# Vector-engine body of the edge pipeline: the place of the edge one-hot build within a step, and the waits around it

A Trainium2 kernel in raw Bass, reviewed for correctness before it was run.

## The reference

~~~python
import numpy as np
import jax
import jax.numpy as jnp
def _softmax(x, axis=-1):
    return jax.nn.softmax(x, axis=axis)
def _gelu(x):
    return jax.nn.gelu(x, approximate=True)
def _silu(x):
    return jax.nn.silu(x)
def _sigmoid(x):
    return jax.nn.sigmoid(x)
def _layernorm(x, axis=-1, eps=1e-05):
    m = jnp.mean(x, axis=axis, keepdims=True)
    v = jnp.var(x, axis=axis, keepdims=True)
    return (x - m) / jnp.sqrt(v + eps)
def _scatter_add(tgt, idx, src, axis=0):
    return tgt.at[idx].add(src)
def _segment_sum(src, seg, n):
    return jax.ops.segment_sum(src, seg, n)
kernel_name = 'mk_gnn_preln_d1_gnn_r8_2a8192'
def setup_inputs(seed: int=0):
    np.random.seed(seed)
    _w = jnp.asarray
    def _rec_inputs():
        import jax
        import jax.numpy as jnp
        _gk = jax.random.key(seed)
        x = -0.0003713 + 1 * jax.random.normal(jax.random.fold_in(_gk, 1), (12500, 256), jnp.float32)
        src = jax.random.randint(jax.random.fold_in(_gk, 2), (200000,), 0, 12500, jnp.int32)
        dst = jax.random.randint(jax.random.fold_in(_gk, 3), (200000,), 0, 12500, jnp.int32)
        _o = jnp.argsort(dst, stable=True)
        src = src[_o]
        dst = dst[_o]
        edge_attr_32 = 0.000216709 + 1.00012 * jax.random.normal(jax.random.fold_in(_gk, 11), (200000, 32), jnp.float32)
        return (x, src, dst, edge_attr_32)
    x, src, dst, edge_attr_32 = _rec_inputs()
    def _L0_gnn_setup():
        import jax, jax.numpy as jnp
        import numpy as np
        N, E, D, H, C = (6250, 100000, 256, 4, 64)
        def _gat_layer(h_in, W, a_s, a_d, b, src, dst, n):
            Hh, Cc = a_s.shape
            h = (h_in @ W).reshape(n, Hh, Cc)
            alpha_s = jnp.sum(h * a_s, axis=-1)
            alpha_d = jnp.sum(h * a_d, axis=-1)
            e = jax.nn.leaky_relu(alpha_s[src] + alpha_d[dst], 0.2)
            m = jax.lax.stop_gradient(jax.ops.segment_max(e, dst, num_segments=n))
            ex = jnp.exp(e - m[dst])
            alpha = ex / jax.ops.segment_sum(ex, dst, num_segments=n)[dst]
            out = jax.ops.segment_sum(h[src] * alpha[:, :, None], dst, num_segments=n)
            return out.reshape(n, Hh * Cc) + b
        key = jax.random.key(seed)
        ks = jax.random.split(key, 12)
        x = jax.random.normal(ks[0], (N, D), dtype=jnp.float32)
        src = jax.random.randint(ks[1], (E,), 0, N, dtype=jnp.int32)
        dst = jax.random.randint(ks[2], (E,), 0, N, dtype=jnp.int32)
        dst = jnp.where(dst == src, (dst + 1) % N, dst)
        edge_index = jnp.stack([src, dst], axis=0)
        edge_attr = jax.random.normal(ks[3], (E, 32), dtype=jnp.float32)
        s = 1.0 / np.sqrt(D)
        sc = 1.0 / np.sqrt(C)
        return {'x': x, 'edge_index': edge_index, 'edge_attr': edge_attr, 'W0': jax.random.normal(ks[4], (D, H * C), dtype=jnp.float32) * s, 'a_src0': jax.random.normal(ks[5], (H, C), dtype=jnp.float32) * sc, 'a_dst0': jax.random.normal(ks[6], (H, C), dtype=jnp.float32) * sc, 'b0': jnp.zeros((H * C,), dtype=jnp.float32), 'W1': jax.random.normal(ks[7], (H * C, H * C), dtype=jnp.float32) * s, 'a_src1': jax.random.normal(ks[8], (H, C), dtype=jnp.float32) * sc, 'a_dst1': jax.random.normal(ks[9], (H, C), dtype=jnp.float32) * sc, 'b1': jnp.zeros((H * C,), dtype=jnp.float32)}
    _L0_gnn_all = _L0_gnn_setup()
    _L0_gnn_in = {k: v for k, v in _L0_gnn_all.items() if k in ('W0', 'a_src0', 'a_dst0', 'b0', 'W1', 'a_src1', 'a_dst1', 'b1')}
    del _L0_gnn_all
    return {'x': x, 'src': src, 'dst': dst, 'edge_attr_32': edge_attr_32, 'L0_gnn_W0': _L0_gnn_in['W0'], 'L0_gnn_a_src0': _L0_gnn_in['a_src0'], 'L0_gnn_a_dst0': _L0_gnn_in['a_dst0'], 'L0_gnn_b0': _L0_gnn_in['b0'], 'L0_gnn_W1': _L0_gnn_in['W1'], 'L0_gnn_a_src1': _L0_gnn_in['a_src1'], 'L0_gnn_a_dst1': _L0_gnn_in['a_dst1'], 'L0_gnn_b1': _L0_gnn_in['b1']}
def reference(x, src, dst, edge_attr_32, L0_gnn_W0, L0_gnn_a_src0, L0_gnn_a_dst0, L0_gnn_b0, L0_gnn_W1, L0_gnn_a_src1, L0_gnn_a_dst1, L0_gnn_b1):
    import jax
    import jax.numpy as jnp
    def _L0_gnn_ref(x, edge_index, edge_attr, W0, a_src0, a_dst0, b0, W1, a_src1, a_dst1, b1):
        import jax, jax.numpy as jnp
        import numpy as np
        N, E, D, H, C = (6250, 100000, 256, 4, 64)
        def _gat_layer(h_in, W, a_s, a_d, b, src, dst, n):
            Hh, Cc = a_s.shape
            h = (h_in @ W).reshape(n, Hh, Cc)
            alpha_s = jnp.sum(h * a_s, axis=-1)
            alpha_d = jnp.sum(h * a_d, axis=-1)
            e = jax.nn.leaky_relu(alpha_s[src] + alpha_d[dst], 0.2)
            m = jax.lax.stop_gradient(jax.ops.segment_max(e, dst, num_segments=n))
            ex = jnp.exp(e - m[dst])
            alpha = ex / jax.ops.segment_sum(ex, dst, num_segments=n)[dst]
            out = jax.ops.segment_sum(h[src] * alpha[:, :, None], dst, num_segments=n)
            return out.reshape(n, Hh * Cc) + b
        n = x.shape[0]
        loops = jnp.arange(n, dtype=edge_index.dtype)
        src = jnp.concatenate([edge_index[0], loops])
        dst = jnp.concatenate([edge_index[1], loops])
        h = jax.nn.gelu(_gat_layer(x, W0, a_src0, a_dst0, b0, src, dst, n), approximate=False)
        h = jax.nn.gelu(_gat_layer(h, W1, a_src1, a_dst1, b1, src, dst, n), approximate=False)
        return h
    edge_index = jnp.stack([src, dst])
    h = jnp.maximum(_layernorm(x, axis=-1), 0.0)
    x = x + _L0_gnn_ref(h, edge_index, edge_attr_32, L0_gnn_W0, L0_gnn_a_src0, L0_gnn_a_dst0, L0_gnn_b0, L0_gnn_W1, L0_gnn_a_src1, L0_gnn_a_dst1, L0_gnn_b1)
    return x
_drawn_inputs = setup_inputs
def setup_inputs(seed=0):
    import zlib
    import numpy as np
    out = dict(_drawn_inputs(seed))
    spreads = {'L0_gnn_b0': (0.0, 0.1), 'L0_gnn_b1': (0.0, 0.1)}
    factors = {'L0_gnn_a_src0': 5.079,
     'L0_gnn_a_dst0': 8.0,
     'L0_gnn_a_src1': 8.0,
     'L0_gnn_a_dst1': 22.601}
    for name, (base, spread) in spreads.items():
        noise = np.random.default_rng([zlib.crc32(name.encode()), seed]).standard_normal(out[name].shape)
        drawn = base * np.exp(spread * noise) if base else spread * noise
        out[name] = jnp.asarray(drawn.astype(out[name].dtype))
    for name, factor in factors.items():
        out[name] = (out[name] * factor).astype(out[name].dtype)
    return out
~~~

## The kernel before

This version passed the check below.

Parts that the change does not touch are left out, as marked.

~~~python
from contextlib import ExitStack
import concourse.bass as bass
from concourse import mybir
ALU = mybir.AluOpType
ACT = mybir.ActivationFunctionType
AX = mybir.AxisListType
F32 = mybir.dt.float32
BF16 = mybir.dt.bfloat16
I32 = mybir.dt.int32
I16 = mybir.dt.int16
P = 128
BIG = 1.0e30
def wide(ap, axis, n):
    shape = list(ap.shape)
    return ap.unsqueeze(axis).broadcast_to(shape[:axis] + [n] + shape[axis:])
def two_layer_graph_attention(nc, x, src, dst, edge_attr, W0, a_src0, a_dst0, b0, W1, a_src1, a_dst1, b1, out):
    N, D = x.shape
    E = src.shape[0]
    H, C = a_src0.shape
    HC = H * C
    HW = C + 2
    ROW = H * HW
    KC = D // P
    SLOTS = 14
    CH = SLOTS * P
    CHUNKS = -(-E // CH)
    FULL = E // CH
    TAIL = E - FULL * CH
    NB = 4
    STEPS = -(-(CHUNKS + N // P) // (2 * NB)) * (2 * NB)
    HALF_STEPS = STEPS // 2
    CAP = 20000.0
    LEAST = 1.0e-30
    PARTS = [(0, 4), (4, 7), (7, 10), (10, SLOTS)]
    DVE_PARTS = 3
    QUARTERS = 4
    assert CHUNKS == FULL + 1 and CHUNKS % NB == 0 and CHUNKS < P and D == HC and KC == 2 and N < CAP
    GROUP = 4
    GROUPS = N // (GROUP * P)
    REST = N - GROUPS * GROUP * P
    XB = 4
    TURNS = GROUPS // XB
    assert GROUPS % XB == 0 and P < REST <= 2 * P
    with ExitStack() as ctx:
        def sb(name, shape, dt=F32):
            return ctx.enter_context(nc.sbuf_tensor(name, shape, dt))
        def sem(name):
            return ctx.enter_context(nc.semaphore(name))
        def dram(name, shape, dt):
            return nc.dram_tensor(name, shape, dt, kind="Internal").ap()
        table = [dram("table0", [N, ROW], F32), dram("table1", [N, ROW], F32)]
        E_DST, E_FIRST, E_LAST, E_TURN, E_SRC = range(5)
        edges = dram("edges", [CHUNKS + 1, P, 5 * SLOTS], F32)
        dst_row = dram("dst_row", [CHUNKS + 1, CH], I16)
        M_A, M_B, M_X, M_Y = range(4)
        marks = dram("marks", [CHUNKS + 1, 4 * P], F32)
        bank = [ctx.enter_context(nc.psum_tensor(f"bank{i}", [P, 512], F32)) for i in range(8)]
# ... lines 58 to 63 left out
        G = [rows_all[:, u] for u in range(NB)]
        G4 = [g.rearrange("p t (h c) -> p t h c", h=H) for g in G]
        CR = CHUNKS + 1
# ... lines 67 to 103 left out
        F_BASE, F_HEIR, F_CHUNK = range(3)
        field = sb("field", [HALF_STEPS, 3, 2])
        steps = sb("steps", [P, 3, 2 * STEPS])
        T_CHUNK, T_BASE = range(2)
# ... lines 108 to 129 left out
        SQ = 32
        QUADS = P // SQ
# ... lines 132 to 135 left out
        PITCH = SLOTS + 1
# ... lines 137 to 141 left out
        RP = P + 3
# ... lines 143 to 199 left out
        step_sems = ("dloc_ready adT_ready turn_ready node_ready onehotT_ready part0_ready rest_ready part1_ready parts_ready ad_done "
                     "value_ready ahead_ready behind_ready run_ready onehot_ready rowT_done prior_ready a_ready b_ready carry_ready "
                     "carryT_done of_node_ready known_ready reach_ready reached_ready max_ready pre_ready logit_ready fall_ready "
                     "w_ready wcol_ready wmax_ready act_weighted sum_done weight1_ready weightr_ready mmax_ready absent_ready emax_ready total_max_ready "
                     "self_z_ready old_z_ready max_z_ready node_l_ready node_d_ready no_old_ready old_max_ready least_max_ready share_ready old_part_ready own_part_ready "
                     "total_ready weight_ready inv_ready summed_ready mean_ready heir_ready old_done "
                     "act_ready actT_done actT_copied row_done row_copied y_ready").split()
        s = {n: sem(n) for n in step_sems}
        s["weighted"] = [sem(f"weighted{k}") for k in range(DVE_PARTS)]
        for n in "edge_landed mark_landed self_landed x2_landed landed".split():
            s[n] = [sem(f"{n}{u}") for u in range(NB)]
        s["dst_landed"] = [sem(f"dst_landed{k}") for k in range(2)]
# ... lines 212 to 224 left out
        class Step:
# ... lines 226 to 231 left out
            def done(self, back):
# ... lines 233 to 236 left out
                return self.counts[at]
            def landed(self, each):
                return self.i * each + each
        ROLES = 5
# ... lines 241 to 256 left out
        CONSTS, ALL_CONSTS = 9, 17
        PIECE = 320
        PIECES = P * 5 * SLOTS // PIECE
        STORES = PIECES + 5
        assert PIECES * PIECE == P * 5 * SLOTS
        WHOLE, LAST = [P] * GROUP, [P, REST - P]
# ... lines 263 to 339 left out
        def _(pool):
# ... lines 341 to 419 left out
            for L in range(2):
# ... lines 421 to 426 left out
                with nc.gpsimd.Fori(0, rounds_ + 1) as r:
                    counts = {}
                    for u in range(NB):
                        t = Step(pool, L, r, rounds_, u, counts)
                        pool.wait_ge(s["sum_done"], t.done(3))
                        pool.wait_ge(s["edge_landed"][u], t.landed(16))
                        nc.gpsimd.sem_inc(gathers_begun, 1)
                        index = edge[u][:, E_SRC, :].bitcast(I32)
                        for j in range(SLOTS):
                            nc.gpsimd.indirect_dma_start(
                                out=G[u][:, j, :], out_offset=None, in_=table[L][0:N, :],
                                in_offset=bass.IndirectOffsetOnAxis(ap=index[:, j:j + 1], axis=0)).then_inc(s["landed"][u], 16)
        @block.scalar
        def _(act):
# ... lines 441 to 524 left out
            def store(t):
# ... lines 526 to 533 left out
                else:
# ... lines 535 to 537 left out
                    act.dma_start(out[bass.ds(base, P), :], y_out[t.half][:]).then_inc(stored, 16)
            def act_body(stored_, finished, weighed, landed, known_):
                if weighed:
                    exponentials(weighed)
# ... lines 542 to 553 left out
        def _(dve):
# ... lines 555 to 668 left out
                    copy_tile(g, t)
            dve.wait_ge(w_landed[0], 16)
            dve.wait_ge(a_landed[0], 32)
            for a in range(2):
                logit_columns(0, a).then_inc(w_ext_ready, 1)
            stats_group(Group(0, 0))
            scales_group(Group(0, 0))
            count_up()
            LIST = TURNS - 4
            with nc.vector.Fori(0, LIST) as i:
                for j in range(XB):
                    between(Group(i, j), Group(i, j + 1))
            between(Group(LIST, 0), Group(LIST, 1))
            find_gaps()
            between(Group(LIST, 1), Group(LIST, 2))
            find_windows()
            between(Group(LIST, 2), Group(LIST, 3))
            find_chunks()
            between(Group(LIST, 3), Group(LIST, 4))
            find_places()
            between(Group(LIST + 1, 0), Group(LIST + 1, 1))
            find_nths()
            between(Group(LIST + 1, 1), Group(LIST + 1, 2))
            find_ends()
            between(Group(LIST + 1, 2), Group(LIST + 1, 3))
            find_bases()
            between(Group(LIST + 1, 3), Group(LIST + 1, 4))
            fill_fields()
            between(Group(LIST + 2, 0), Group(LIST + 2, 1))
            count_rounds()
            dve.wait_ge(w_landed[1], 16)
            dve.wait_ge(a_landed[1], 32)
            between(Group(LIST + 2, 1), Group(LIST + 2, 2))
            logit_columns(1, 0)
            between(Group(LIST + 2, 2), Group(LIST + 2, 3))
            logit_columns(1, 1)
            between(Group(LIST + 2, 3), Group(LIST + 2, 4))
            head_columns(1)
            between(Group(LIST + 3, 0), Group(LIST + 3, 1))
            spread_steps(0)
            between(Group(LIST + 3, 1), Group(LIST + 3, 2))
            spread_steps(1)
            between(Group(LIST + 3, 2), Group(LIST + 3, 3))
            link(spread_integers(0))
            between(Group(LIST + 3, 3), Group(LIST + 3, 4))
            spread_integers(1).then_inc(steps_ready, 1)
            for t in range(len(LAST)):
                copy_tile(Group(TURNS, 0), t)
            dve.wait_ge(bias_landed, 32)
            dve.wait_ge(hnT_copied[1], GROUPS * GROUP // 2 + 1 + 1)
            nc.vector.tensor_copy(numbers, iota_f[:]).then_inc(numbers_ready, 1)
            dve.wait_ge(numbers_ready, 1)
            def logits_of(u):
                return self_row[u][:].rearrange("p (h c) -> p c h", h=H)[:, C:HW, :]
            def one_hots_of_nodes(t):
                dve.wait_ge(s["edge_landed"][t.u], t.landed(16))
                nc.vector.tensor_scalar(node[:], node_f[:], steps[:, F_BASE, bass.ds(t.k, 1)], None, ALU.add).then_inc(s["node_ready"], 1)
                nc.vector.tensor_copy(turn[:, 0:H * PITCH].rearrange("p (h t) -> p h t", t=PITCH)[:, :, 1:SLOTS],
                                      wide(edge[t.u][:, E_TURN, 1:SLOTS], 1, H)).then_inc(s["turn_ready"], 1)
                dve.wait_ge(s["carry_ready"], t.done(1))
                nc.vector.tensor_copy(runs[:, 0:1], runs[:, P:P + 1]).then_inc(s["prior_ready"], 1)
                dve.wait_ge(s["dst_landed"][t.half], (t.i * 2 + t.u // 2) * 16 + 16)
                dve.wait_ge(s["node_ready"], t.done(0))
                flat = onehotT[t.half][:].rearrange("d t e -> d (t e)")
                for n in range(QUARTERS):
                    of = slice(n * CH // QUARTERS, (n + 1) * CH // QUARTERS)
                    last = nc.vector.tensor_scalar(flat[:, of], dst_b[t.half][:, of], node[:, 0:1], None, ALU.is_equal)
                last.then_inc(s["onehotT_ready"], 1)
            def logit_parts(t):
                of = logits_of(t.u)
                dve.wait_ge(s["self_landed"][t.u], t.landed(16))
                nc.vector.tensor_copy(part[0], wide(of, 1, QUADS)).then_inc(s["part0_ready"], 1)
                dve.wait_ge(s["part0_ready"], t.done(0))
                nc.vector.tensor_tensor(logit_r[:], of, part[0][:, 0], ALU.subtract).then_inc(s["rest_ready"], 1)
                dve.wait_ge(s["rest_ready"], t.done(0))
                nc.vector.tensor_copy(part[1], wide(logit_r[:], 1, QUADS)).then_inc(s["part1_ready"], 1)
                dve.wait_ge(s["part1_ready"], t.done(0))
                nc.vector.tensor_tensor(part[2], wide(logit_r[:], 1, QUADS), part[1], ALU.subtract).then_inc(s["parts_ready"], 1)
            def weigh(t, nth):
                t0, t1 = PARTS[nth]
                if nth == 0:
                    dve.wait_ge(s["wcol_ready"], t.done(0))
                    nc.vector.tensor_tensor(G4[t.u][:, :, :, C + 1].rearrange("p t h -> p h t"), edge_w.rearrange("p (t h) -> p h t", h=H),
                                            value[:, 1, :, 0:SLOTS], ALU.mult).then_inc(s["wmax_ready"], 1)
                rows = G[t.u][:, t0:t1, :].rearrange("p t (h c) -> p (t h) c", h=H)
                nc.vector.tensor_tensor(rows[:, :, 0:C], rows[:, :, 0:C], wide(edge_w[:, t0 * H:t1 * H], 2, C), ALU.mult
                                        ).then_inc(s["weighted"][nth], 1)
            def take_values(t):
                dve.wait_ge(s["landed"][t.u], t.landed(16 * SLOTS))
                nc.vector.tensor_copy(value[:, 0, :, 0:SLOTS], G4[t.u][:, :, :, C].rearrange("p t h -> p h t")).then_inc(s["value_ready"], 1)
            def scan_runs(t):
                flat = value[:, 0].rearrange("p h t -> p (h t)")
                size = H * PITCH
                dve.wait_ge(s["value_ready"], t.done(0))
                nc.vector.tensor_tensor_scan(ahead[:].rearrange("p h t -> p (h t)"), turn[:, 0:size], flat, 0.0, ALU.add, ALU.max
                                             ).then_inc(s["ahead_ready"], 1)
                nc.vector.tensor_tensor_scan(behind[:].rearrange("p h t -> p (h t)")[:, ::-1], turn[:, 1:size + 1][:, ::-1], flat[:, ::-1],
                                             0.0, ALU.add, ALU.max).then_inc(s["behind_ready"], 1)
            def one_hots_of_edges(t):
                nc.vector.tensor_scalar(dloc[:], edge[t.u][:, E_DST, :], steps[:, F_BASE, bass.ds(t.k, 1)], None, ALU.subtract
                                        ).then_inc(s["dloc_ready"], 1)
                dve.wait_ge(s["dloc_ready"], t.done(0))
                nc.vector.tensor_tensor(onehot[t.half][:], wide(numbers, 1, SLOTS), wide(dloc[:], 2, P), ALU.is_equal
                                        ).then_inc(s["onehot_ready"], 1)
            def run_maxima(t):
                dve.wait_ge(s["behind_ready"], t.done(0))
                nc.vector.tensor_tensor(run_max[:], ahead[:], behind[:], ALU.max).then_inc(s["run_ready"], 1)
            def scan_partitions(t):
                dve.wait_ge(s["mark_landed"][t.u], t.landed(16))
                dve.wait_ge(s["rowT_done"], t.done(0))
                nc.vector.tensor_tensor_scan(runs[:, 1:P + 1], mark[t.u][:, M_A, :], bank[1][0:H, 0:P], runs[:, 0:1], ALU.add, ALU.max
                                             ).then_inc(s["a_ready"], 1)
                nc.vector.tensor_tensor_scan(runs[:, RP - 1:RP - 1 + P][:, ::-1], mark[t.u][:, M_B, ::-1], bank[1][0:H, P:2 * P][:, ::-1],
                                             -BIG, ALU.add, ALU.max).then_inc(s["b_ready"], 1)
                dve.wait_ge(s["b_ready"], t.done(0))
                nc.vector.tensor_tensor(carry[:], runs[:].rearrange("h (k g) -> h k g", k=2)[:, :, 0:P], mark[t.u][:, M_X:M_Y + 1, :], ALU.add
                                        ).then_inc(s["carry_ready"], 1)
            def node_shares(t):
                S = bank[3 + t.half][:, 0:ROW].rearrange("p (h c) -> p h c", h=H)
                own = logits_of(t.u)
                old = bank[5][:, 0:ROW].rearrange("p (h c) -> p h c", h=H)
                dve.wait_ge(s["old_done"], t.done(0))
                nc.vector.tensor_scalar(no_old[:], old[:, :, C], 0.0, -BIG, ALU.is_le, ALU.mult).then_inc(s["no_old_ready"], 1)
                dve.wait_ge(s["sum_done"], t.done(0))
                nc.vector.tensor_scalar(weight_1[:], S[:, :, C], LEAST, None, ALU.max).then_inc(s["weight1_ready"], 1)
                dve.wait_ge(s["no_old_ready"], t.done(0))
                nc.vector.tensor_tensor(old_max[:], old[:, :, C + 1], no_old[:], ALU.add).then_inc(s["old_max_ready"], 1)
                dve.wait_ge(s["weight1_ready"], t.done(0))
                nc.vector.reciprocal(weight_r[:], weight_1[:]).then_inc(s["weightr_ready"], 1)
                nc.vector.tensor_scalar(absent[:], S[:, :, C], LEAST, -BIG, ALU.is_lt, ALU.mult).then_inc(s["absent_ready"], 1)
                dve.wait_ge(s["weightr_ready"], t.done(0))
                nc.vector.tensor_tensor(mean_max[:], S[:, :, C + 1], weight_r[:], ALU.mult).then_inc(s["mmax_ready"], 1)
                dve.wait_ge(s["old_max_ready"], t.done(0))
                nc.vector.tensor_tensor(least_max[:], old_max[:], own[:, 0], ALU.max).then_inc(s["least_max_ready"], 1)
                dve.wait_ge(s["mmax_ready"], t.done(0))
                nc.vector.tensor_tensor(edge_max[:], mean_max[:], absent[:], ALU.add).then_inc(s["emax_ready"], 1)
                nc.vector.tensor_tensor(node_z[:, 0], own[:, 0], own[:, 1], ALU.add).then_inc(s["self_z_ready"], 1)
                dve.wait_ge(s["emax_ready"], t.done(0))
                nc.vector.tensor_tensor(total[:, :, C + 1], edge_max[:], least_max[:], ALU.max).then_inc(s["total_max_ready"], 1)
                nc.vector.tensor_tensor(node_z[:, 1], old_max[:], own[:, 1], ALU.add).then_inc(s["old_z_ready"], 1)
                dve.wait_ge(s["total_max_ready"], t.done(0))
                nc.vector.tensor_tensor(node_z[:, 2], total[:, :, C + 1], own[:, 1], ALU.add).then_inc(s["max_z_ready"], 1)
                dve.wait_ge(s["max_z_ready"], t.done(0))
                nc.vector.scalar_tensor_tensor(out=node_l[:], in0=node_z[:], scalar=0.2, in1=node_z[:], op0=ALU.mult, op1=ALU.max
                                               ).then_inc(s["node_l_ready"], 1)
                dve.wait_ge(s["node_l_ready"], t.done(0))
                nc.vector.tensor_tensor(node_d[:], node_l[:, 0:2], node_l[:, 2:3].broadcast_to([P, 2, H]), ALU.subtract).then_inc(s["node_d_ready"], 1)
            def logits_of_edges(t):
                dve.wait_ge(s["ad_done"], t.done(0))
                nc.vector.transpose(node_logit[:], bank[0][:, 0:SLOTS * SQ]).then_inc(s["adT_ready"], 1)
                dve.wait_ge(s["adT_ready"], t.done(0))
                nc.vector.tensor_reduce(of_node[:].rearrange("p k h t -> p (k h) t"),
                                        node_logit[:].rearrange("p (t c) -> p t c", c=SQ)[:, :, 0:6 * H].rearrange("p t (q a) -> p a t q", a=2 * H),
                                        AX.X, ALU.add).then_inc(s["of_node_ready"], 1)
                dve.wait_ge(s["of_node_ready"], t.done(0))
                nc.vector.tensor_tensor(known[:], run_max[:, :, 0:SLOTS], of_node[:, 0], ALU.max).then_inc(s["known_ready"], 1)
            def falls(t):
                dve.wait_ge(s["carryT_done"], t.done(0))
                nc.vector.tensor_tensor(reach[:], wide(edge[t.u][:, E_FIRST:E_LAST + 1, :], 2, H),
                                        wide(carries.rearrange("p (k h) -> p k h", k=2), 3, SLOTS), ALU.add
                                        ).then_inc(s["reach_ready"], 1)
                dve.wait_ge(s["reach_ready"], t.done(0))
                nc.vector.tensor_tensor(reached[:], reach[:, 0], reach[:, 1], ALU.max).then_inc(s["reached_ready"], 1)
                dve.wait_ge(s["reached_ready"], t.done(0))
                nc.vector.tensor_tensor(value[:, 1, :, 0:SLOTS], reached[:], known[:], ALU.max).then_inc(s["max_ready"], 1)
                dve.wait_ge(s["max_ready"], t.done(0))
                nc.vector.tensor_tensor(pre[:], value[:, :, :, 0:SLOTS], wide(of_node[:, 1], 1, 2), ALU.add).then_inc(s["pre_ready"], 1)
                dve.wait_ge(s["pre_ready"], t.done(0))
                nc.vector.scalar_tensor_tensor(out=logit[:], in0=pre[:], scalar=0.2, in1=pre[:], op0=ALU.mult, op1=ALU.max
                                               ).then_inc(s["logit_ready"], 1)
                dve.wait_ge(s["logit_ready"], t.done(0))
                nc.vector.tensor_tensor(fall[:], logit[:, 0], logit[:, 1], ALU.subtract).then_inc(s["fall_ready"], 1)
            def node_totals(t):
                S = bank[3 + t.half][:, 0:ROW].rearrange("p (h c) -> p h c", h=H)
                dve.wait_ge(s["old_part_ready"], t.done(0))
                nc.vector.tensor_tensor(total[:, :, 0:C + 1], old_part[:], S[:, :, 0:C + 1], ALU.add).then_inc(s["total_ready"], 1)
                nc.vector.tensor_scalar(heir[:], iota_f[:], steps[:, F_HEIR, bass.ds(t.k, 1)], node_f[:, 0:1], ALU.add, ALU.is_equal).then_inc(s["heir_ready"], 1)
            def node_means(t):
                dve.wait_ge(s["total_ready"], t.done(0))
                nc.vector.tensor_tensor(weight[:], total[:, :, C], share[:, 0], ALU.add).then_inc(s["weight_ready"], 1)
                dve.wait_ge(s["own_part_ready"], t.done(0))
                nc.vector.tensor_tensor(summed[:], total[:, :, 0:C], own_part[:], ALU.add).then_inc(s["summed_ready"], 1)
                dve.wait_ge(s["weight_ready"], t.done(0))
                nc.vector.reciprocal(inv[:], weight[:]).then_inc(s["inv_ready"], 1)
                dve.wait_ge(s["inv_ready"], t.done(0))
                dve.wait_ge(s["act_ready"], t.done(1))
                for h in range(H):
                    last = nc.vector.scalar_tensor_tensor(out=mean_o[:, h * C:(h + 1) * C], in0=summed[:, h, :], scalar=inv[:, h:h + 1],
                                                          in1=bias[:, t.L, h * C:(h + 1) * C], op0=ALU.mult, op1=ALU.add)
                last.then_inc(s["mean_ready"], 1)
            def residual(t):
                if t.L == 1:
                    dve.wait_ge(s["x2_landed"][t.u], t.r * 16 + (t.at // NB) * 16 + 16)
                    dve.wait_ge(s["act_ready"], t.done(0))
                    dve.wait_ge(stored, t.k * 16)
                    nc.vector.tensor_tensor(y_out[t.half][:], act_p, x_row[t.u][:], ALU.add).then_inc(s["y_ready"], 1)
            def dve_body(stored_, finished, weighed, landed, known_):
                if weighed:
                    falls(weighed)
                if landed:
                    take_values(landed)
                    scan_runs(landed)
                    run_maxima(landed)
                if weighed:
                    for nth in range(DVE_PARTS):
                        weigh(weighed, nth)
                if landed:
                    scan_partitions(landed)
                if finished:
                    node_shares(finished)
                if landed:
                    one_hots_of_edges(landed)
                    logits_of_edges(landed)
                if finished:
                    node_totals(finished)
                    node_means(finished)
                if known_:
                    one_hots_of_nodes(known_)
                    logit_parts(known_)
                if finished:
                    residual(finished)
            pipeline(nc.vector, dve_body)
        @block.tensor
        def _(pe):
            pe.wait_ge(const_ready, CONSTS)
            def spread_fields():
                pe.wait_ge(fields_ready, 1)
                for f in range(3):
                    for j in range(2):
                        at = (f % 2) * STEPS + j * HALF_STEPS
                        last = nc.tensor.matmul(bank[7 * (1 - f // 2)][:, at:at + HALF_STEPS], field[:, f, j:j + 1].broadcast_to([HALF_STEPS, P]),
                                                ident[0:HALF_STEPS, 0:HALF_STEPS], start=True, stop=True)
                last.then_inc(fields_done, 1)
            def transpose_tile(g, t):
                k, r = t % 2, g.sizes[t]
                pe.wait_ge(hnT_copied[k], g.n * GROUP + g.b * GROUP // 2 + t // 2 + 1)
                pe.wait_ge(normed[g.b], g.n * GROUP + t + 1 + 1)
                for j in range(KC):
                    last = nc.tensor.transpose(bank[1 + k][:, j * P:j * P + r], hn[g.b][0:r, t, j * P:(j + 1) * P], ident[0:r, 0:r])
                last.then_inc(hnT_done[k], 1)
            def tile_rows(g, t):
                k, r = t % 2, g.sizes[t]
                if g.b == 0:
                    pe.wait_ge(rows_copied[1], g.n * GROUP + 1)
                else:
                    pe.wait_ge(rows_copied[0], g.n * GROUP + t + 1 + 1)
                pe.wait_ge(hnT_copied[k], g.n * GROUP + g.b * GROUP // 2 + t // 2 + 1 + 1)
                for j in range(KC):
                    last = nc.tensor.matmul(bank[3 + t][0:r, 0:ROW], hnT[k][:, j, 0:r], w_ext[:, 0, j, :],
                                            start=(j == 0), stop=(j == KC - 1))
                last.then_inc(rows_done[k], 1)
            def dense_group(g, after):
                for t in range(len(g.sizes)):
                    if t + 1 < len(g.sizes):
                        transpose_tile(g, t + 1)
                    elif after:
                        transpose_tile(after, 0)
                    tile_rows(g, t)
            transpose_tile(Group(0, 0), 0)
            pe.wait_ge(base_ready, 1)
            nc.tensor.matmul(bank[0][:, 0:CR], ones[0:1, :], base_f[:], start=True, stop=True).then_inc(bases_done, 1)
            pe.wait_ge(columns_ready, 1)
            pe.wait_ge(w_ext_ready, 2)
            with nc.tensor.Fori(0, TURNS - 1) as i:
                for j in range(XB):
                    dense_group(Group(i, j), Group(i, j + 1))
            spread_fields()
            for j in range(XB):
                dense_group(Group(TURNS - 1, j), Group(TURNS - 1, j + 1))
            dense_group(Group(TURNS, 0), None)
            pe.wait_ge(rows_copied[0], GROUPS // 2 * GROUP + len(LAST) + 1)
            pe.wait_ge(rows_copied[1], GROUPS // 2 * GROUP + 1)
            pe.wait_ge(steps_ready, 1)
            def logits_to_edges(t):
                pe.wait_ge(s["parts_ready"], t.done(0))
                of = onehotT[t.half][:].rearrange("d t (q i) -> d q t i", q=QUADS)
                for q in range(QUADS):
                    last = nc.tensor.matmul(bank[0][:, 0:SLOTS * SQ], logit_p[:, q * P:(q + 1) * P], of[:, q], start=(q == 0), stop=(q == QUADS - 1))
                last.then_inc(s["ad_done"], 1)
            def ends_to_rows(t):
                pe.wait_ge(s["behind_ready"], t.done(0))
                nc.tensor.transpose(bank[1][0:H, 0:P], ahead[:, :, SLOTS - 1], ident[:])
                nc.tensor.transpose(bank[1][0:H, P:2 * P], behind[:, :, 0], ident[:]).then_inc(s["rowT_done"], 1)
            def carries_back(t):
                pe.wait_ge(s["carry_ready"], t.done(0))
                nc.tensor.sem_inc(carries_begun, 1)
                nc.tensor.transpose(carries[:, 0:H], carry[:, 0, :], ident[0:H, 0:H])
                nc.tensor.transpose(carries[:, H:2 * H], carry[:, 1, :], ident[0:H, 0:H]).then_inc(s["carryT_done"], 1)
            def sum_up(t, part):
                t0, t1 = PARTS[part]
                pe.wait_ge(s["act_weighted"] if part == DVE_PARTS else s["weighted"][part], t.done(0))
                for j in range(t0, t1):
                    last = nc.tensor.matmul(bank[3 + t.half][:, 0:ROW], onehot[t.half][:, j, :], G[t.u][:, j, :],
                                            start=(j == 0), stop=(j == SLOTS - 1))
                if part == DVE_PARTS:
                    last.then_inc(s["sum_done"], 1)
            def hand_over(t):
                pe.wait_ge(s["heir_ready"], t.done(1))
                nc.tensor.matmul(bank[5][:, 0:ROW], heir[:], total[:].rearrange("p h c -> p (h c)"), start=True, stop=True
                                 ).then_inc(s["old_done"], 1)
            def transpose_act(t):
                if t.L == 0:
                    pe.wait_ge(s["act_ready"], t.done(0))
                    for j in range(KC):
                        last = nc.tensor.transpose(bank[6][:, j * P:(j + 1) * P], act_o[t.half][:, j * P:(j + 1) * P], ident[:])
                    last.then_inc(s["actT_done"], 1)
            def next_rows(t):
                if t.L == 0:
                    pe.wait_ge(s["actT_copied"], t.done(0))
                    for j in range(KC):
                        last = nc.tensor.matmul(bank[7][:, 0:ROW], act_oT[:, j, :], w_ext[:, 1, j, :],
                                                start=(j == 0), stop=(j == KC - 1))
                    last.then_inc(s["row_done"], 1)
            def pe_body(stored_, finished, weighed, landed, known_):
                if stored_:
                    transpose_act(stored_)
                if landed:
                    ends_to_rows(landed)
                if finished:
                    hand_over(finished)
                if weighed:
                    sum_up(weighed, 0)
                if stored_:
                    next_rows(stored_)
                if weighed:
                    sum_up(weighed, 1)
                if landed:
                    carries_back(landed)
                if weighed:
                    sum_up(weighed, 2)
                    sum_up(weighed, 3)
                if known_:
                    logits_to_edges(known_)
            pipeline(nc.tensor, pe_body)
_INS = ["x", "src", "dst", "edge_attr_32", "L0_gnn_W0", "L0_gnn_a_src0", "L0_gnn_a_dst0", "L0_gnn_b0",
        "L0_gnn_W1", "L0_gnn_a_src1", "L0_gnn_a_dst1", "L0_gnn_b1"]
_OUTS = [((12500, 256), "float32")]
def kernel(**inputs):
    import numpy as _np
    import concourse.bacc as _bacc
    from concourse import mybir as _mybir
    from concourse.bass_utils import run_bass_kernel_spmd as _run
    nc = _bacc.Bacc("TRN2", target_bir_lowering=False, num_devices=1)
    arrays, args = {}, []
    for name in _INS:
        a = _np.ascontiguousarray(inputs[name])
        arrays[f"in_{name}_dram"] = a
        args.append(nc.dram_tensor(f"in_{name}_dram", a.shape, _mybir.dt.from_np(a.dtype), kind="ExternalInput").ap())
    for i, (shape, dtype) in enumerate(_OUTS):
        dt = _mybir.dt.from_np(_np.dtype(dtype))
        args.append(nc.dram_tensor(f"out_{i}_dram", shape, dt, kind="ExternalOutput").ap())
    two_layer_graph_attention(nc, *args)
    r = _run(nc, [arrays], core_ids=[0])
    got = tuple(r.results[0][f"out_{i}_dram"] for i in range(len(_OUTS)))
    return got[0]
~~~

## The change

The change builds the one-hot matrix of the landed step's edges earlier in the Vector engine's body, right after `falls(weighed)`. Vector work that depends on neither the gathered rows nor the new weights then fills the time in which ScalarE computes the exponentials and the gathers finish. The old position got its protection of `onehot[half]` from the `sum_done` wait in `node_shares`, so the new position carries its own wait, `landed.done(2)`. Values and buffers are meant to stay the same.

~~~diff
--- before.py
+++ after.py
@@ -865,8 +865,10 @@
             def dve_body(stored_, finished, weighed, landed, known_):
                 if weighed:
                     falls(weighed)
                 if landed:
+                    dve.wait_ge(s["sum_done"], landed.done(2))
+                    one_hots_of_edges(landed)
                     take_values(landed)
                     scan_runs(landed)
                     run_maxima(landed)
                 if weighed:
@@ -876,9 +878,8 @@
                     scan_partitions(landed)
                 if finished:
                     node_shares(finished)
                 if landed:
-                    one_hots_of_edges(landed)
                     logits_of_edges(landed)
                 if finished:
                     node_totals(finished)
                     node_means(finished)
~~~

## The check

The check is the build for the chip, then a run in the instruction-level simulator with its race detector on. The run must end, and the outputs must be finite and agree with the reference within bounds. The ways it can end:

A. it passes
B. a data race: two accesses to the same memory (SBUF, PSUM or DRAM) that nothing orders, a PSUM bank conflict among them
C. a semaphore race: a wait that different increments can meet, or an increment or clear that is not ordered with a wait and can change what the wait sees
D. deadlock or hang: instructions wait on each other for ever, whether the build finds the cycle, the simulator stops, or the run times out
E. NaN or inf turns up in an output or on the way
F. wrong values: finite, but they differ from the reference by more than the check allows
G. a read of memory that was never written or still holds another tile's data, or an access out of bounds
H. the build refuses the kernel: no space, an operand or instruction that the hardware rules do not allow, or a check of the builder such as low-precision accumulation
I. the chip stops the program with an error

## The review, before the run

In body b the roles are known = b, landed = b-1, weighed = b-2, finished = b-3 and stored = b-4. `done(0)` is the count after a step's own increment.

**Reuse of `onehot[half]`: safe.** `one_hots_of_edges(b-1)` overwrites the half that PE read in `sum_up(b-3)`. The added `dve.wait_ge(s["sum_done"], landed.done(2))` asks for step b-3, the same count as `finished.done(0)` in `node_shares`. PE then reads the new half after `weighted[0]` of step b-1, which DVE raises one body later.

**Deadlock: none found.** `sum_up(b-3)` runs in PE body b-1. Of DVE's signals, `behind_ready` and `carry_ready` of b-2, `heir_ready` of b-5 and `weighted` of b-3 stand in front of it. DVE raises all of these in body b-1 or earlier. `act_weighted` of b-3 follows `falls(b-3)`, also in body b-1. Nothing there needs DVE body b.

**Counts.** In the pipeline `sum_done` rises once per step, from PE only. In layer 0 the landed step 0 asks for 0 + 1 - 2 = -1. If the first round is peeled, this -1 may be an immediate rather than a register, which leaves a small build risk. In layer 1 the count was reached long before.

**Inputs.** `edge[t.u]` was waited for in `one_hots_of_nodes` one body earlier. Reading it sooner cannot collide with its reload. `dloc` has one writer and one reader, both on DVE, with `dloc_ready` between them. No visible engine uses `onehot_ready` or `dloc_ready` as a stand-in for later DVE work.

**PSUM: the doubtful place.** The one-hot compare reads `wide(numbers, 1, SLOTS)`. `numbers` is used without `[:]`, like `carries`, which PE writes and so must be PSUM. Its fill waits for `hnT_copied[1]`, the copies out of `bank[1 + k]` with k = 1. So `numbers` appears to live in `bank[2]`.

`edge_w` has the same form: `edge_w.rearrange("p (t h) -> p h t", h=H)` on a bare access pattern, 56 flat columns. That fits a slice of a bank written by ScalarE.

The other banks all have PE writes in this phase:
- bank 0 has `logits_to_edges`;
- bank 1 has `ends_to_rows`;
- banks 3 and 4 have the sums;
- bank 5 has `hand_over`;
- banks 6 and 7 have the layer-0 transposes and rows.

`bank[2]` is the only one PE leaves alone in this phase, so `edge_w` very likely shares it with `numbers`.

In the old order this sharing is clean. ScalarE writes `edge_w` after `fall_ready`, `weigh` waits for `wcol_ready`, and only then does DVE read `numbers`. The next `fall_ready` comes after that read.

In the new order, `falls(b-2)` raises `fall_ready` and releases `exponentials(b-2)` on ScalarE. DVE then goes on to the compare, 14 × 128 = 1792 elements per partition read against `numbers`. DVE's first wait on `wcol_ready` comes later, in `weigh`. The new `sum_done` wait concerns step b-3 and orders nothing against ScalarE's work on step b-2.

The Trainium skill's "PSUM — Partial Sum Buffer" says two engines on one bank and quadrant collide even at disjoint columns. Both accesses cover all 128 partitions. This recurs in nearly every body that has a weighed and a landed step.

The layout lines and ScalarE's `exponentials` are not shown, so the shared bank is an inference. If `edge_w` lies in SBUF or in another bank, the move looks sound.

**Numerics, shapes, uninitialised reads.** The instructions and operands are unchanged, so the values are the same. `numbers` and `steps` are ready before the pipeline starts.

The place that deserves the least trust is the compare against `numbers` between `falls(weighed)` and the `wcol_ready` wait.

A 0.35, B 0.51, C 0.02, D 0.04, E 0.01, F 0.02, G 0.01, H 0.03, I 0.01

Forecast: B

## The result

The version failed with a data race.

~~~text
PsumBankConflict: PSUM bank conflict (core 0): DVE READ(bank2) and the earlier Activation WRITE(bank2) both use PSUM bank 2, partitions 0-31, and nothing orders them: the earlier instruction is Activation instruction #255 and engine DVE is only synchronized with Activation instructions through #252. Two engines may not access one 2048-byte PSUM bank within the same 32-partition quadrant at the same time, reads included and whether or not their bytes overlap (here partitions 0-127 on Activation and 0-127 on DVE): the bank is one single-ported RAM per partition and the hardware does not arbitrate. On trn2 the NEFF runs to completion and NRT reports TRAINIUM_NC_ERROR_TYPE_PSUM_COLLISION (NRT_EXEC_COMPLETED_WITH_ERR, code 1004), a colliding read can return corrupted data and a colliding Activation or DVE write is mostly dropped; measured for every pairing of a PE write, an Activation read or write and a DVE read or write in one block, clean across quadrants and across banks. Order the two with a semaphore wait, or put them on different banks. (neuron-cc's scheduler fences such pairs, in a pass concourse does not run; Tile serializes the accesses to each PSUM bank.)
Prior Instruction I-1692 : ACT Activation wait:S[fall_ready]>=5 out=[dt.float32@bank2_set:[[512, 128], [1, 4], [4, 14]]] in=[dt.float32@fall_set:[[56, 128], [1, 56]], 0, 1, 0] func=ActivationFunctionType.Exp  update:S[w_ready]++1
Current Instruction I-3720 : DVE TensorTensor wait:S[dloc_ready]>=6 out=[dt.float32@onehot1_set:[[1792, 128], [1, 1792]]] in=[dt.float32@bank2_set+128:[[512, 128], [0, 14], [1, 128]], dt.float32@dloc_set:[[14, 128], [1, 14], [0, 128]]] op=AluOpType.is_equal  update:S[onehot_ready]++1
~~~

## The repair

A later version passed the same check. Against the failing version:

~~~diff
--- before.py
+++ after.py
@@ -857,23 +857,24 @@
                                                           in1=bias[:, t.L, h * C:(h + 1) * C], op0=ALU.mult, op1=ALU.add)
                 last.then_inc(s["mean_ready"], 1)
             def residual(t):
                 if t.L == 1:
                     dve.wait_ge(s["x2_landed"][t.u], t.r * 16 + (t.at // NB) * 16 + 16)
                     dve.wait_ge(s["act_ready"], t.done(0))
                     dve.wait_ge(stored, t.k * 16)
                     nc.vector.tensor_tensor(y_out[t.half][:], act_p, x_row[t.u][:], ALU.add).then_inc(s["y_ready"], 1)
             def dve_body(stored_, finished, weighed, landed, known_):
+                if landed:
+                    dve.wait_ge(s["sum_done"], landed.done(2))
+                    one_hots_of_edges(landed)
                 if weighed:
                     falls(weighed)
                 if landed:
-                    dve.wait_ge(s["sum_done"], landed.done(2))
-                    one_hots_of_edges(landed)
                     take_values(landed)
                     scan_runs(landed)
                     run_maxima(landed)
                 if weighed:
                     for nth in range(DVE_PARTS):
                         weigh(weighed, nth)
                 if landed:
                     scan_partitions(landed)
                 if finished:
~~~

## Which parts matter

Each of these was run through the same check:

- only the part of the repair at lines 866 to 866 (from `if weighed:`) of the failing version: failed with a data race ("RaceCondition: Single-core race (core 0) / WRITE(dloc) without proper synchronization with prior op READ(dloc) which is DVE instruction #418, but this WRITE is only synchronized with DVE instructions through #417. / Prior Instruction I-3666 : DVE TensorTensor wait:S[dloc_ready]>=5 out=[dt.float32@onehot0_set:[[1792, 128], [1, 1792]]] in=[dt.float32@bank2_set+128:[[512, 128], [0, 14], [1, 128]], dt.float32@dloc_set:[[14, 128], [1, 14], [0, 128]]] op=AluOpType.is_equal  update:S[onehot_ready]++1")
- only the part of the repair at lines 869 to 870 (from `dve.wait_ge(s["sum_done"], landed.done(2))`) of the failing version: read memory that it had not written, or went out of bounds ("RuntimeError: Attempt to read data for sbuf tensor onehot0 (id: 85) accessed memory that's uninitialized")

## Why

**The fault.** The failing body calls `falls(weighed)` first and `one_hots_of_edges(landed)` straight after it. The last instruction of `falls` ends in `.then_inc(s["fall_ready"], 1)`. That increment releases ScalarE's Exp, which the message prints as `wait:S[fall_ready]>=5`, with its output in `bank2_set` as 4 × 14 = 56 columns. This is the size and layout that `edge_w` has in `weigh`.

DVE meanwhile goes on to the compare `wide(numbers, 1, SLOTS)` against `wide(dloc[:], 2, P)`. The message prints its first input as `bank2_set+128`, 128 columns read 14 times, so `numbers` lies in the same bank. The bytes are disjoint, but the bank and all four quadrants are the same.

Between `fall_ready` and the compare DVE waits on `sum_done` and on `dloc_ready`. The first concerns the sums of the step two before the landed one, and the second is DVE's own count. Neither covers the Exp just released. The wait that follows that work, `dve.wait_ge(s["wcol_ready"], t.done(0))` in `weigh`, comes later in code. Hence "Activation instruction #255" against "only synchronized with Activation instructions through #252".

In the version before the change the compare came after `weigh`, and so after `wcol_ready`. The next Exp could start only after the following body's `falls`. Both sides were ordered.

**The counts.** `fall_ready` 5 and `dloc_ready` 6 are one step apart, as weighed and landed are. The onehot0 and onehot1 in the messages fit a numbering in which the first step's `done(0)` is 5. The report would then fall in the first body that has both roles. The lines that set this start are left out, so it is an inference.

**The repair.** It moves the `sum_done` wait and the call in front of `falls(weighed)`. The compare then stands before the increment that releases this body's Exp. It also stands after the previous body's `weigh`, which waited on `wcol_ready` for the previous Exp. This cures the overlap by real order; it does not merely quiet the check.

**The parts.**
- Adding the new place alone makes the call twice. The compare waits on `dloc_ready`, so DVE is synchronized through #417, which fits the first write of `dloc`. The compare is #418. The second call then writes `dloc` with no wait that covers #418. This is a different race, made by the duplicate.
- Deleting the failing version's place alone leaves no call at all, so `onehot0` is read unwritten.

The two parts are therefore one move, and neither stands alone. The `sum_done` wait protects reuse of `onehot[t.half]`, was already in the failing version, and did not cause the conflict. Whether the repair would pass without it was not run.

**Not settled.** ScalarE's `exponentials` and the declarations of `numbers` and `edge_w` are left out. Which ScalarE instruction raises `wcol_ready` is inferred from the names and from the passing runs. Moving `numbers` to SBUF should also separate the two, but it was not run. Putting the call after the wait on `wcol_ready` is the order of the version before the change, which passed.

## On a chip

Yes, if the two accesses overlap in time: the Trainium skill's "PSUM — Partial Sum Buffer" says that ScalarE and VectorE on one bank and quadrant raise a collision error (status 1004) even at disjoint columns, and that a colliding read mostly returns wrong data. Here that read feeds the edge one-hot, so edges could be summed into wrong nodes. This rests on the skill page and the tool message; nothing was run on a chip.

## The review in hindsight

The review named the cause and the letter. Two steps decided it. It placed `numbers` in `bank[2]` from the fill's wait on `hnT_copied[1]`. It then placed `edge_w` there by elimination, as "the only one PE leaves alone in this phase". The message confirms both: Exp writes 56 columns of bank 2 and the compare reads the same bank at +128. The review also saw that `fall_ready` releases ScalarE while DVE's "first wait on `wcol_ready` comes later, in `weigh`", and that the `sum_done` wait orders nothing against the Exp.

One small flaw probably lies in "asks for 0 + 1 - 2 = -1". That took the counts to start at zero, though the lines that set them are left out. The semaphore values in the two race messages fit a first step whose `done(0)` is 5, so the wait would ask for 3. The forecast did not depend on it.

## What to carry to other kernels

When work is moved within an engine's body, look up which PSUM bank each operand lies in, constants included, and list what other engines do to that bank between the nearest waits. Disjoint columns give no protection, because the conflict goes by bank and 32-partition quadrant, reads included. Moving an instruction in front of a wait on another engine, as here in front of the `wcol_ready` wait, can lose an order that no line stated. A wait added to protect the output buffer does not by itself protect the inputs.
